# A change to a kernel

A Trainium2 kernel in raw Bass. Each change is traced through the code before it is run; then its result is given, and at the end why.

## The inputs

From the reference program:

~~~python
kernel_name = 'mk_flamingo_gated_d1_seqx_r4_f62d6f'
~~~

The reference program's inputs, by name, type and shape:

~~~text
x: float32 [16, 100, 512]
ctx_2048: float32 [16, 361, 512]
mask_BxS2_bf1: bool [16, 361]
g_xattn: float32 [1]
g_ffn: float32 [1]
L0_xattn_Wq: float32 [512, 512]
L0_xattn_Wk: float32 [512, 128]
L0_xattn_Wv: float32 [512, 128]
L0_xattn_Wo: float32 [512, 512]
L0_ffn_w_gate: float32 [2048, 512]
L0_ffn_w_up: float32 [2048, 512]
L0_ffn_w_down: float32 [512, 2048]
L0_ffn_ln_weight: float32 [2048]
~~~

## The kernel

This version passes the check below. Parts that the changes do not touch are left out, as marked.

~~~python
from contextlib import ExitStack
import concourse.bass as bass
from concourse import mybir
F32 = mybir.dt.float32
F32R = mybir.dt.float32r
BF16 = mybir.dt.bfloat16
U8 = mybir.dt.uint8
U16 = mybir.dt.uint16
ALU = mybir.AluOpType
ACT = mybir.ActivationFunctionType
AX_X = mybir.AxisListType.X
P = 128
B, SQ, D = 16, 100, 512
SK = 361
SKP = SK + 1
CT_BUFS = 3
G, HPG, DH = 4, 4, 32
H = G * HPG
HQ = HPG * SQ
C = D // P
CTW = C * SK + 1
F = 2048
FC = F // P
NJ = F // 512
T = B * SQ
NT, TAIL = T // P, T % P
KT = 121
KT_AT = [0, 120, 240]
KT_USED = [120, 120, 121]
UNITS = len(KT_AT) * G
PAIRS = H // 2
ROWS_S = 3 * DH + 5
ROWS = ROWS_S + 2
XG = 4
WCH = 3 * C
QCH = 1024
QN = WCH * F // QCH
MASKED = float(2 ** 100)
ROUND = float(1.5 * 2 ** 23)
MIDDLE = 2 ** 14
LN_EPS, Q_EPS, RMS_EPS = 1e-5, 1e-5, 1e-6
ABS_EARLY = 5
# ... lines 43 to 50 stand in the diff
O_TILES = (2, 3, 4, B)
BEHIND = {0: [("t", 2, 4)],
          1: [("t", 2, 5), ("turn", 1, 0), ("t", 2, 6)],
          2: [("t", 2, 7)],
          3: [("t", 2, 8), ("pv", 2, 0), ("t", 2, 9)],
          4: [],
          5: [("t", 2, 10), ("t", 2, 11), ("pv", 2, 1), ("t", 1, 0), ("t", 1, 1)],
          6: [],
          7: [("t", 1, 2), ("pv", 2, 2), ("t", 1, 3)]}
def flamingo_block(nc, x, ctx_t, mask, gates, wq, wk, wv, wo, w_ffn, ln_w, alibi_q, alibi_k, eye, out):
    base = (nc.sbuf_base + 31) // 32 * 32
    place = [base]
    def at(offset, name, shape, dt):
        return nc.alloc_sbuf_tensor_at(name, shape, dt, offset=offset)
    def size(shape, dt):
        n = 2 if dt == BF16 else 4
        for s in shape[1:]:
            n *= s
        return (n + 31) // 32 * 32
    def new(name, shape, dt):
        t = at(place[0], name, shape, dt)
        place[0] += size(shape, dt)
        return t
    def over(start, *specs):
        got = []
        for name, shape, dt in specs:
            got.append(at(start, name, shape, dt))
            start += size(shape, dt)
        return got, start
    ident = new("ident", [P, P], F32)
    small = new("small", [P, 224], F32)
    ones_keys = new("ones_keys", [P, DH], F32)
    ones_all = new("ones_all", [P, P], F32)
    r_w = place[0]
    w_q = new("w_q", [P, WCH, F], BF16)
    r_o = place[0]
    o_t = new("o_t", [P, HPG, T], F32)
    r_v = place[0]
    v_all = new("v_all", [KT, B, 3 * P], F32)
    r_c = place[0]
    ct = [new(f"ct{i}", [P, CTW], F32) for i in range(CT_BUFS)]
    cth0 = new("cth0", [P, CTW], F32R)
    ctl0 = new("ctl0", [P, CTW], F32R)
    wk_f = new("wk_f", [P, C, P], F32)
    wv_f = new("wv_f", [P, C, P], F32)
    wk_h = new("wk_h", [P, C, P], F32R)
    wk_l = new("wk_l", [P, C, P], F32R)
# ... lines 98 to 106 stand in the diff
    cth, ctl = [cth0, cth1], [ctl0, ctl1]
    end_a = place[0]
    (wq_f, wq_h, wq_l, xh1, abs_a0, abs_a1), e = over(
        r_w, ("wq_f", [P, C, D], F32), ("wq_h", [P, C, D], F32R), ("wq_l", [P, C, D], F32R),
        ("xh1", [P, C, HQ], F32R), ("abs_a0", [P, F], F32), ("abs_a1", [P, F], F32))
    assert e <= r_o
    (k_all,), e = over(r_w, ("k_all", [P, B, 2, SKP], F32R))
    assert e <= r_o
    qhl, e = over(r_o, *((f"qhl{i}", [P, XG, 2, HQ], F32R) for i in range(2)))
    assert e <= r_v
    abs_b = [over(r_o + i * size([P, XG, 2, HQ], F32R), (f"abs_b{i}", [P, F], F32))[0][0] for i in range(2)]
    abs_bufs = [abs_a0, abs_a1, *abs_b]
    (xl0, xl1, xt0), e = over(r_v, ("xl0", [P, C, HQ], F32R), ("xl1", [P, C, HQ], F32R), ("xt0", [SQ, XG, D], F32))
    assert e <= r_c
    (xh0, xt1), r_x = over(r_p, ("xh0", [P, C, HQ], F32R), ("xt1", [SQ, XG, D], F32))
    assert r_x <= end_a
    xh, xl = [xh0, xh1], [xl0, xl1]
    xt = [xt0, xt1]
    nm_q = new("nm_q", [SQ, 2 * H], F32R)
    nm_t = new("nm_t", [2 * H, SQ], F32R)
# ... lines 127 to 133 stand in the diff
    (mask_u, mask_r), e = over(e, ("mask_u", [B, SK], U8), ("mask_r", [B, SK], F32R))
# ... lines 135 to 150 stand in the diff
        ("ob0", [P, D], F32), ("ob1", [P, D], F32), ("sq_junk", [P, F // 2], F32),
        ("y_int", [P, F], BF16), ("lnw_halves", [P, F // 2], F32), ("yq_halves", [P, 8, P], BF16))
    assert e <= end_all
    xq = [xq0, xq1]
    xb, x1, silu_g, z, ob = [xb0, xb1], [x1_0, x1_1], [act0, act1], [z0, z1], [ob0, ob1]
    used = [0]
    def cols(n):
        used[0] += n
        assert used[0] <= small.shape[1]
        return small[:, used[0] - n:used[0]]
    gate_in, gate_t = cols(2), cols(2)
    minus_half, minus_round = cols(1), cols(1)
    round_mid, minus_mid = cols(1), cols(1)
    round_up = cols(1)
    bn6 = [cols(6 * XG) for _ in range(2)]
    mv = [cols(2 * XG) for _ in range(2)]
    var_eps = [cols(XG) for _ in range(2)]
    rstd = [cols(XG) for _ in range(2)]
    w_abs = cols(WCH)
    w_sum, w_mean, w_scale = cols(3), cols(3), cols(3)
    f_bn, f_mv, f_ve, f_rstd = cols(6), cols(2), cols(1), cols(1)
    f_am, f_amc, f_inv, f_s = cols(1), cols(1), cols(1), cols(1)
    f_cg, f_c, f_c2 = [cols(1), cols(1)], [cols(1), cols(1)], [cols(1), cols(1)]
    f_ssq, f_zmax = cols(2), cols(2)
    f_cc, f_var, f_r, f_f, f_zm, f_ym, f_yi = (cols(1) for _ in range(7))
    f_half = cols(2)
    f_qs, f_dq = [cols(1), cols(1)], [cols(1), cols(1)]
    w_g, w_u, w_dg = cols(1), cols(1), cols(1)
    q_scratch = nc.dram_tensor("q_scratch", [B, 2, P, HQ], F32, kind="Internal").ap()
    m_scratch = nc.dram_tensor("m_scratch", [B, SK], F32, kind="Internal").ap()
    x_rows = x.rearrange("b q d -> (b q) d")
    out_rows = out.rearrange("b q d -> (b q) d")
    ctx = ExitStack()
    with ctx:
        def psum(name, shape):
            return ctx.enter_context(nc.psum_tensor(name, shape, F32))
        def sem(name):
            return ctx.enter_context(nc.semaphore(name))
        bank = [psum(f"bank{i}", [P, 512]) for i in range(4)]
        wide = [psum(f"wide{i}", [P, 2, 512]) for i in range(2)]
        bank4 = [wide[0][:, 0, :], wide[0][:, 1, :], wide[1][:, 0, :], wide[1][:, 1, :]]
        pool_passed, dve_passed = sem("pool_passed"), sem("dve_passed")
        const_in = sem("const_in")
        wq_in, wkv_in = sem("wq_in"), sem("wkv_in")
        wo_in = sem("wo_in")
        consts_set = sem("consts_set")
# ... lines 197 to 203 stand in the diff
        wk_high, wk_low = sem("wk_high"), sem("wk_low")
        wo_high, wo_low = sem("wo_high"), sem("wo_low")
        x_in = [sem(f"x_in{i}") for i in range(2)]
        x_first = [sem(f"x_first{i}") for i in range(XG)]
        bn_done, mv_done, var_set, rstd_set = sem("bn_done"), sem("mv_done"), sem("var_set"), sem("rstd_set")
        xn_ready, xt_done = sem("xn_ready"), sem("xt_done")
        xh_ready, xl_ready = sem("xh_ready"), sem("xl_ready")
        q_done, qh_ready, ql_ready = sem("q_done"), sem("qh_ready"), sem("ql_ready")
        q_stored = [sem(f"q_stored{i}") for i in range(2)]
        abs_loaded = [sem(f"abs_loaded{i}") for i in range(4)]
        abs_done = sem("abs_done")
        wstat = sem("wstat")
        w_total = sem("w_total")
        w_scale_set = sem("w_scale_set")
        quant_loaded = [sem(f"quant_loaded{i}") for i in range(2)]
        quant_step, quant_done = sem("quant_step"), sem("quant_done")
        ct_in = [sem(f"ct_in{i}") for i in range(CT_BUFS)]
        cth_ready, ctl_ready = sem("cth_ready"), sem("ctl_ready")
        k_done, v_done, v_ready = sem("k_done"), sem("v_done"), sem("v_ready")
        kh_ready, kl_ready = sem("kh_ready"), sem("kl_ready")
        qk_in = [sem(f"qk_in{i}") for i in range(SLOTS)]
        s_done, s_maxed = sem("s_done"), sem("s_maxed")
        nm_split, nm_turned, nm_ready, nm_in = sem("nm_split"), sem("nm_turned"), sem("nm_ready"), sem("nm_in")
        st_done, exp_done = sem("st_done"), sem("exp_done")
# ... lines 228 to 235 left out
        xb_in = [sem(f"xb_in{i}") for i in range(2)]
        oh_ready, ol_ready, wo_done = sem("oh_ready"), sem("ol_ready"), sem("wo_done")
        x1_ready, ln_step, f_rstd_set = sem("x1_ready"), sem("ln_step"), sem("f_rstd_set")
        xd_ready, scale_step, scales_ready, c_ready = sem("xd_ready"), sem("scale_step"), sem("scales_ready"), sem("c_ready")
        ident_set = sem("ident_set")
        xq_rounded, first_turned, first_ready = sem("xq_rounded"), sem("first_turned"), sem("first_ready")
        x_whole, xq_turned = sem("x_whole"), sem("xq_turned")
        gu_done, silu_done, h_done = sem("gu_done"), sem("silu_done"), sem("h_done")
        sq_done, z_done, zmax_done = sem("sq_done"), sem("z_done"), sem("zmax_done")
        rms_step, rms_sum_set, rms_var_set, rms_set = sem("rms_step"), sem("rms_sum_set"), sem("rms_var_set"), sem("rms_set")
        qs_ready, dq_ready = sem("qs_ready"), sem("dq_ready")
        x1_kept = sem("x1_kept")
        y_rounded = sem("y_rounded")
        y_whole = [sem(f"y_whole{n}") for n in range(2)]
        y_turned = [sem(f"y_turned{n}") for n in range(2)]
        down_done, out_ready = sem("down_done"), sem("out_ready")
        out_stored = [sem(f"out_stored{i}") for i in range(2)]
        def pairs_loop(eng, first, count, step):
            with eng.Fori(0, count // 2) as i:
                for j in range(2):
                    step(i * 2 + (first + j), (first + j) % 2, i + (first + j) // 2)
        def abs_buffer(n):
            return n % 2 if n < ABS_EARLY else 2 + (n - ABS_EARLY) % 2
        def abs_count(n):
            return (n if n < ABS_EARLY else n - ABS_EARLY) // 2 + 1
# ... lines 261 to 267 stand in the diff
            pairs_loop(eng, 3, 6, step)
            for t, rows in ((9, (P, P, P)), (10, (P, P, TAIL)), (11, (P, P, 0))):
                step(t, t % 2, t // 2, *rows)
        block = ctx.enter_context(nc.Block())
        @block.sync
        def _(sp):
            def load_x(s):
                if s >= 2:
                    sp.wait_ge(xt_done, (s - 1) * C)
                sp.dma_start(xt[s % 2][:, :, :], x[s * XG:(s + 1) * XG].rearrange("b q d -> q b d")).then_inc(x_in[s % 2], 16)
            for k in range(XG):
                sp.dma_start(xt[0][:, k, :], x[k]).then_inc(x_first[k], 16)
            for dst, src in ((ident[:, :], eye), (gate_in, gates.rearrange("(a n) -> a n", a=1).broadcast_to([P, 2])),
                             (aq_f[96:101, :, :], alibi_q), (ak_f[96:103, :, :], alibi_k), (mask_u[:, :], mask)):
                sp.dma_start(dst, src).then_inc(const_in, 16)
            sp.dma_start(wq_f[:, :, :], wq).then_inc(wq_in, 16)
            load_x(1)
            for dst, src in ((wk_f, wk), (wv_f, wv)):
                for a in range(C):
                    sp.dma_start(dst[32 * a:32 * a + 32, :, :], src[:, a, :].rearrange("(i c) n -> i c n", c=C)).then_inc(wkv_in, 16)
            load_x(2)
            load_x(3)
            sp.wait_ge(mask_set, 1)
            sp.dma_start(m_scratch, mask_r[:, :].bitcast(F32)).then_inc(mask_stored, 16)
            def store_q(s):
                sp.wait_ge(qh_ready, (s + 1) * HPG)
                sp.wait_ge(ql_ready, (s + 1) * HPG)
                for k in range(XG):
                    sp.dma_start(q_scratch[s * XG + k].rearrange("t p n -> p t n"),
                                 qhl[s % 2][:, k, :, :].bitcast(F32)).then_inc(q_stored[s % 2], 16)
            def load_ct(b):
                if b >= CT_BUFS:
                    sp.wait_ge(v_done, b - CT_BUFS + 1)
                    sp.wait_ge(ctl_ready, b - CT_BUFS + 1)
                sp.dma_start(ct[b % CT_BUFS][:, 0:C * SK], ctx_t[b].rearrange("(p c) s -> p (c s)", p=P)).then_inc(ct_in[b % CT_BUFS], 16)
            for s in range(B // XG):
                store_q(s)
                if s == 0:
                    sp.wait_ge(pads_set, 1)
                if s < CT_BUFS:
                    load_ct(s)
            def store_max(b):
                sp.wait_ge(nm_ready, b + 1)
                for part in range(2):
                    sp.dma_start(qs[b % SLOTS][ROWS_S + part:ROWS_S + part + 1, :, :].bitcast(F32).rearrange("p g (h q) -> p (g h) q", h=HPG),
                                 nm_t[H * part:H * part + H, :].bitcast(F32)).then_inc(nm_in, 16)
            def load_qk(b):
                slot = b % SLOTS
                q, n = q_scratch[b:b + 1], "o t (d g) n -> (o t d) g n"
                for rows, src in ((qs[slot][0:2 * DH], q), (qs[slot][2 * DH:3 * DH], q[:, 0:1])):
                    sp.dma_start(rows.bitcast(F32), src.rearrange(n, g=G)).then_inc(qk_in[slot], 16)
# ... lines 319 to 327 stand in the diff
                if b + CT_BUFS < B:
                    load_ct(b + CT_BUFS)
                if b in QK_STEPS:
                    i = QK_STEPS[b]
                    if i == 0:
                        sp.wait_ge(mask_stored, 16)
                        sp.wait_ge(alibi_set, 6)
                        for k in range(2):
                            sp.wait_ge(q_stored[k], 16 * (B // 2))
# ... lines 337 to 350 stand in the diff
            def load_xb(t, par, rows=P):
                if not (isinstance(t, int) and t < 2):
                    sp.wait_ge(x1_ready, t - 1)
                for r in range(0, P, rows):
                    sp.dma_start(xb[par][r:r + rows, :], x_rows[bass.ds(t * P, rows)]).then_inc(xb_in[par], 16)
            for b in range(1, B + 1):
                attention_step(b)
                if b == 14:
                    sp.wait_ge(pv_done, 36)
                    load_xb(0, 0)
                    load_xb(1, 1)
            sp.wait_ge(quant_done, QN)
            sp.dma_start(lnw[:, :], ln_w.rearrange("(a n) -> a n", a=1).broadcast_to([P, F])).then_inc(lnw_in, 16)
            def store_out(t, par, rows=P):
                sp.wait_ge(out_ready, t + 1)
                sp.dma_start(out_rows[bass.ds(t * P, rows)], ob[par][0:rows, :]).then_inc(out_stored[par], 16)
            def turn_y(t, rows=P):
                if not (isinstance(t, int) and t == 0):
                    sp.wait_ge(down_done, t)
                for n in range(2):
                    sp.wait_ge(y_whole[n], t + 1)
                    sp.dma_start_transpose(yq[:, 8 * n:8 * n + 8, 0:rows],
                                           y_int[0:rows, F // 2 * n:F // 2 * (n + 1)]).then_inc(y_turned[n], 16)
            def turn_xq(t, rows=P):
# ... lines 375 to 377 left out
                sp.dma_start_transpose(xq[t % 2][:, :, 0:rows], x_int[0:rows, :]).then_inc(xq_turned, 16)
# ... lines 379 to 388 left out
                    load_xb(t + 3, (t + 3) % 2, P if t + 3 < NT else TAIL)
                if t == 1:
                    sp.wait_ge(pv_done, B * 3)
                    for i in range(2):
                        sp.dma_start(lnw_halves[64 * i:64 * i + 64, :],
                                     ln_w.rearrange("(a n) -> a n", a=2)[i:i + 1].broadcast_to([64, F // 2])).then_inc(halves_in, 16)
                store_out(t - 1, (t - 1) % 2)
                turn_y(t)
            turn_y_halves()
            store_out(NT - 1, 1)
            store_out(NT, 0, TAIL)
            sp.wait_ge(out_stored[0], 16 * 7)
            sp.wait_ge(out_stored[1], 16 * 6)
        @block.gpsimd
        def _(pool):
            def passed():
                pool.sem_inc(pool_passed, 1)
            def x_rstd(s, par, turn):
                pool.wait_ge(mv_done, (s + 1) * XG)
                passed()
                nc.gpsimd.tensor_scalar(var_eps[par][0:SQ, :], mv[par][0:SQ, 1:2 * XG:2], LN_EPS, None, ALU.add).then_inc(var_set, 1)
                pool.wait_ge(var_set, s + 1)
                nc.gpsimd.tensor_tensor(rstd[par][0:SQ, :], var_eps[par][0:SQ, :],
                                        minus_half[0:SQ, :].broadcast_to([SQ, XG]), ALU.pow).then_inc(rstd_set, 1)
# ... lines 413 to 423 stand in the diff
            def load_quant(n):
                nc.gpsimd.dma_start(quant_in[n % 2][:, :], w_ffn[n // 2, :, n % 2 * QCH:(n % 2 + 1) * QCH]).then_inc(quant_loaded[n % 2], 16)
            def quantise(n):
                buf = quant_in[n % 2][:, :]
                pool.wait_ge(quant_loaded[n % 2], (n // 2 + 1) * 16)
                nc.gpsimd.tensor_scalar(buf, buf, w_scale[:, n // 8:n // 8 + 1], ROUND, ALU.mult, ALU.add).then_inc(quant_step, 1)
                pool.wait_ge(quant_step, n * 2 + 1)
                nc.gpsimd.tensor_scalar(buf, buf, ROUND + 1.0, ROUND - 1.0, ALU.min, ALU.max).then_inc(quant_step, 1)
                pool.wait_ge(quant_step, n * 2 + 2)
                b = min((QUANT_BYTES * (n + 1) - 1) // STORED_K, B - 1)
                pool.wait_ge(qk_in[b % SLOTS], qk_count(b))
                nc.gpsimd.tensor_scalar(w_q[:, n // 2, n % 2 * QCH:(n % 2 + 1) * QCH], buf, -ROUND, 1.0, ALU.add, ALU.mult).then_inc(quant_done, 1)
                if n + 2 < QN:
                    pool.wait_ge(quant_done, n + 1)
# ... lines 438 to 444 stand in the diff
            def ln_rstd(t, rows=P):
                pool.wait_ge(ln_step, t * 2 + 2)
                passed()
                nc.gpsimd.tensor_scalar(f_ve[0:rows], f_mv[0:rows, 1:2], LN_EPS, None, ALU.add).then_inc(f_rstd_set, 1)
                pool.wait_ge(f_rstd_set, t * 2 + 1)
                nc.gpsimd.tensor_tensor(f_rstd[0:rows], f_ve[0:rows], minus_half[0:rows], ALU.pow).then_inc(f_rstd_set, 1)
            def o_low(t, rows=P):
                pool.wait_ge(oh_ready, t + 1)
                for r in range(0, P, rows):
                    op = nc.gpsimd.tensor_tensor(ol[:, :, r:r + rows], o_t[:, :, bass.ds(t * P, rows)], oh[:, :, r:r + rows].bitcast(F32),
                                                 ALU.subtract)
                op.then_inc(ol_ready, 1)
            def weigh(t, par, blocks, rows=P):
                for j in blocks:
                    if j == 0 and not (isinstance(t, int) and t < 2):
                        pool.wait_ge(y_whole[0], t - 1)
                        pool.wait_ge(y_whole[1], t - 1)
                    pool.wait_ge(h_done, t * NJ + (j + 1))
                    c = slice(512 * j, 512 * j + 512)
                    nc.gpsimd.tensor_tensor(z[par][0:rows, c], h[0:rows, c], lnw[0:rows, c], ALU.mult).then_inc(z_done, 1)
            def y_first(t, par, rows=P):
                pool.wait_ge(y_rounded, t * 2 + 1)
                if not (isinstance(t, int) and t == 0):
                    pool.wait_ge(y_turned[0], t * 16)
# ... lines 469 to 476 left out
            def keep_x1(t, par, turn, rows=P):
                pool.wait_ge(x1_ready, t + 1)
                if not (isinstance(t, int) and t < 2):
# ... lines 480 to 482 left out
            def ffn_step(t, par, turn, rows=P, ahead=P, ahead2=P):
                second = isinstance(t, int) and t == 1
                if second:
                    weigh(t, par, (0,), rows)
                if not (isinstance(t, int) and t == 0):
                    y_first(t - 1, 1 - par)
                if ahead and not (isinstance(t, int) and t == 0):
# ... lines 490 to 510 left out
        def _(act):
            def copy_high(dst, src, scale=1.0):
                return nc.scalar.activation(dst, src, ACT.Identity, scale=scale)
            def x_high(s):
                for c in range(C):
                    act.wait_ge(xt_done, s * C + (c + 1))
                    if c == 0 and s > 1:
                        act.wait_ge(q_done, (s - 1) * HPG)
                    copy_high(xh[s % 2][:, c, :], bank[c][:, 0:HQ]).then_inc(xh_ready, 1)
# ... lines 520 to 531 left out
            def q_high(s, heads):
                for h in heads:
                    act.wait_ge(q_done, s * HPG + (h + 1))
                    if h == 0 and s > 1:
                        act.wait_ge(q_stored[s % 2], 16 * XG * (s // 2))
                    copy_high(qhl[s % 2][:, :, 0, h * SQ:(h + 1) * SQ], bank4[h][:, 0:HQ].rearrange("p (b q) -> p b q", b=XG),
# ... lines 538 to 567 left out
            def ctx_step(b):
# ... lines 569 to 575 left out
                copy_high(k_all[:, b, 0, :], bank[b % 2][:, 0:SKP]).then_inc(kh_ready, 1)
# ... lines 577 to 582 left out
            def exps(b, *units):
                for j in units:
                    act.wait_ge(st_done, b * UNITS + (j + 1))
                    if j % G == 0 and b > 0:
                        act.wait_ge(pv_done, b * 3 - (2 - j // G))
                    nc.scalar.activation(p_t[:, j, :], bank[j % 2][0:KT, 0:HQ], ACT.Exp).then_inc(exp_done, 1)
# ... lines 589 to 593 left out
            def keep_pv(b):
                act.wait_ge(pv_done, b * 3 + 3)
                nc.scalar.activation(o_t[:, :, b * SQ:(b + 1) * SQ], bank[2][:, 0:HQ].rearrange("p (h q) -> p h q", h=HPG),
                                     ACT.Identity).then_inc(o_copied, 1)
            def keep_sums(b):
                if b > 0:
                    act.wait_ge(newton_step, b * 2 - 1)
                nc.scalar.activation(sum_kept[:, :], bank[3][:, 0:HQ], ACT.Identity).then_inc(o_copied, 1)
            def log_sums(b):
                act.wait_ge(o_copied, b * 2 + 2)
                if not (isinstance(b, int) and b == 0):
                    act.wait_ge(o_ready, b)
                nc.scalar.activation(log_sum[:, :], sum_kept[:, :], ACT.Ln).then_inc(log_ready, 1)
            def inverse_sums(b):
                act.wait_ge(log_ready, b + 1)
                nc.scalar.activation(inv_sum[:, :], log_sum[:, :], ACT.Exp, scale=-1.0).then_inc(inv_ready, 1)
            def o_high(t, rows=P):
                if isinstance(t, int) and t < 4:
                    act.wait_ge(o_ready, O_TILES[t])
                if not (isinstance(t, int) and t == 0):
                    act.wait_ge(wo_done, t)
                for r in range(0, P, rows):
                    op = copy_high(oh[:, :, r:r + rows], o_t[:, :, bass.ds(t * P, rows)])
                op.then_inc(oh_ready, 1)
            def xq_round(t, rows=P):
                act.wait_ge(scales_ready, t + 1)
                if isinstance(t, int) and t == 1:
                    act.wait_ge(first_turned, 1)
                elif not (isinstance(t, int) and t == 0):
                    act.wait_ge(x_whole, t - 1)
                nc.scalar.activation(xq_f[0:rows, :], xd[0:rows, :], ACT.Identity,
                                     bias=(round_mid if isinstance(t, int) and t == 0 else round_up)[0:rows],
                                     scale=f_s[0:rows]).then_inc(xq_rounded, 1)
            def xq_whole(t, rows=P):
                act.wait_ge(xq_rounded, t + 1)
                if not (isinstance(t, int) and t == 1):
                    act.wait_ge(xq_turned, (t - 1) * 16)
                nc.scalar.activation(x_int[0:rows, :], xq_f[0:rows, :], ACT.Identity, bias=minus_round[0:rows]).then_inc(x_whole, 1)
# ... lines 632 to 666 left out
            for b in range(1, B + 1):
                attention_step(b)
                if b == 9:
                    act.wait_ge(wo_in, 64)
                    copy_high(wo_h[:, :, :], wo_f[:, :, :]).then_inc(wo_high, 1)
# ... lines 672 to 675 left out
            def silu(t, par, j, rows=P):
# ... lines 677 to 679 left out
                if not (isinstance(t, int) and t == 0 and j < 2):
# ... lines 681 to 683 left out
            def square(t, n, rows):
                act.wait_ge(h_done, t * NJ + 2 * (n + 1))
                if not (isinstance(t, int) and t == 0 and n == 0):
                    act.wait_ge(sq_done, t * 2 + n)
                if n == 0 and not (isinstance(t, int) and t == 0):
# ... lines 689 to 697 left out
            def y_second(t, par, rows=P):
                act.wait_ge(y_rounded, t * 2 + 2)
                if not (isinstance(t, int) and t == 0):
# ... lines 701 to 704 left out
            def ffn_step(t, par, turn, rows=P, ahead=P, ahead2=P):
                behind = not (isinstance(t, int) and t == 0)
                second = isinstance(t, int) and t == 1
# ... lines 708 to 749 left out
        def _(dve):
# ... lines 751 to 757 left out
            nc.vector.memset(ct[0][:, C * SK:CTW], 0.0)
            nc.vector.memset(ct[1][:, C * SK:CTW], 0.0)
            nc.vector.memset(ct[2][:, C * SK:CTW], 0.0).then_inc(pads_set, 1)
# ... lines 761 to 775 left out
            def x_low(s):
                for c in range(C):
                    dve.wait_ge(xh_ready, s * C + c + 1)
                    nc.vector.tensor_tensor(xl[s % 2][:, c, :], bank[c][:, 0:HQ], xh[s % 2][:, c, :].bitcast(F32), ALU.subtract).then_inc(xl_ready, 1)
            def q_low(s, heads):
                for h in heads:
                    dve.wait_ge(qh_ready, s * HPG + h + 1)
                    nc.vector.scalar_tensor_tensor(
                        out=qhl[s % 2][:, :, 1, h * SQ:(h + 1) * SQ], in0=bank4[h][:, 0:HQ].rearrange("p (b q) -> p b q", b=XG),
                        scalar=float(DH) ** -0.5, in1=qhl[s % 2][:, :, 0, h * SQ:(h + 1) * SQ].bitcast(F32),
                        op0=ALU.mult, op1=ALU.subtract).then_inc(ql_ready, 1)
            def constant_rows(i):
                dve.wait_ge(const_in, 80)
                nc.vector.tensor_copy(qs[i][96:101, :, :], aq_f[96:101, :, :]).then_inc(alibi_set, 1)
                nc.vector.tensor_copy(ks[i][96:103, :, :], ak_f[96:103, :, :]).then_inc(alibi_set, 1)
# ... lines 791 to 817 left out
            def ctx_step(b):
# ... lines 819 to 821 left out
                nc.vector.tensor_tensor(k_all[:, b, 1, :], bank[b % 2][:, 0:SKP], k_all[:, b, 0, :].bitcast(F32), ALU.subtract).then_inc(kl_ready, 1)
# ... lines 823 to 825 left out
            def weight_scales():
                dve.wait_ge(w_total, 1)
                nc.vector.tensor_scalar(w_mean, wide[1][:, 1, 400:403], 1.0 / (D * F), Q_EPS, ALU.mult, ALU.max).then_inc(wstat, 1)
# ... lines 829 to 834 left out
            def largest_scores(b, u):
                dve.wait_ge(s_done, b * PAIRS + (u + 1))
                nc.vector.tensor_reduce(row_max[b % 2][:, 2 * u:2 * u + 2], wide[u % 2][0:SQ, :, 0:SK], AX_X, ALU.max).then_inc(s_maxed, 1)
# ... lines 838 to 845 left out
            def normalise(b, step):
                if step == 0:
                    dve.wait_ge(inv_ready, b + 1)
                    nc.vector.tensor_tensor(log_sum[:, :], sum_kept[:, :], inv_sum[:, :], ALU.mult).then_inc(newton_step, 1)
                elif step == 1:
                    dve.wait_ge(newton_step, b * 2 + 1)
                    nc.vector.scalar_tensor_tensor(out=log_sum[:, :], in0=log_sum[:, :], scalar=2.0, in1=inv_sum[:, :],
                                                   op0=ALU.subtract, op1=ALU.mult).then_inc(newton_step, 1)
                else:
                    dve.wait_ge(newton_step, b * 2 + 2)
                    o = o_t[:, :, bass.ds(b * SQ, SQ)]
                    nc.vector.scalar_tensor_tensor(out=o, in0=o, scalar=-1.0, in1=log_sum[:, :].rearrange("p (h q) -> p h q", h=HPG),
# ... lines 858 to 868 left out
            def normalise_last():
# ... lines 870 to 873 left out
                nc.vector.tensor_tensor(o, o, inv_sum[:, :].rearrange("p (h q) -> p h q", h=HPG), ALU.mult).then_inc(o_ready, 1)
# ... lines 875 to 877 left out
            for b in range(2, B):
# ... lines 879 to 884 left out
                if b == 10:
                    dve.wait_ge(wo_high, 1)
                    nc.vector.tensor_tensor(wo_l[:, :, :], wo_f[:, :, :], wo_h[:, :, :].bitcast(F32), ALU.subtract).then_inc(wo_low, 1)
            def residual(t, par, turn, rows=P):
                r = slice(0, rows)
                dve.wait_ge(wo_done, t + 1)
                dve.wait_ge(xb_in[par], turn * 16 + (32 if isinstance(t, int) and t == NT else 16))
                if not (isinstance(t, int) and t < 2):
                    dve.wait_ge(x1_kept, t - 1)
                product = wide[t][:, t, :] if isinstance(t, int) and t < 2 else bank[0][:, :]
# ... lines 895 to 903 left out
            def center(t, par, rows=P):
                r = slice(0, rows)
                dve.wait_ge(ln_step, t * 2 + 2)
                if not (isinstance(t, int) and t == 0):
                    dve.wait_ge(xq_rounded, t)
                nc.vector.tensor_scalar(xd[r, :], x1[par][r, :], f_mv[r, 0:1], None, ALU.subtract).then_inc(xd_ready, 1)
            def xd_largest(t, rows=P):
                r = slice(0, rows)
                dve.wait_ge(xd_ready, t + 1)
                nc.vector.tensor_reduce(f_am[r], xd[r, :], AX_X, ALU.max, apply_absolute_value=True).then_inc(scale_step, 1)
            def xq_scales(t, par, rows=P):
                r = slice(0, rows)
                dve.wait_ge(f_rstd_set, t * 2 + 2)
                dve.wait_ge(scale_step, t * 3 + 1)
                nc.vector.tensor_scalar(f_amc[r], f_am[r], f_rstd[r], Q_EPS, ALU.mult, ALU.max).then_inc(scale_step, 1)
                dve.wait_ge(scale_step, t * 3 + 2)
                nc.vector.reciprocal(f_inv[r], f_amc[r]).then_inc(scale_step, 1)
                nc.vector.tensor_scalar(f_cg[par][r], f_amc[r], w_g[r], None, ALU.mult).then_inc(c_ready, 1)
                dve.wait_ge(scale_step, t * 3 + 3)
                nc.vector.tensor_scalar(f_s[r], f_inv[r], f_rstd[r], 127.0, ALU.mult, ALU.mult).then_inc(scales_ready, 1)
            def h_factors(t, par, rows=P):
                r = slice(0, rows)
                nc.vector.tensor_scalar(f_c[par][r], f_amc[r], w_u[r], None, ALU.mult).then_inc(c_ready, 1)
                dve.wait_ge(c_ready, t * 3 + 2)
                nc.vector.tensor_scalar(f_c2[par][r], f_c[par][r], f_c[par][r], 1.0 / F, ALU.mult, ALU.mult).then_inc(c_ready, 1)
# ... lines 929 to 935 stand in the diff
            def largest(t, par, n, rows=P):
                r = slice(0, rows)
                dve.wait_ge(z_done, t * NJ + 2 * (n + 1))
                nc.vector.tensor_reduce(f_zmax[r, n:n + 1], z[par][r, F // 2 * n:F // 2 * (n + 1)], AX_X, ALU.max,
                                        apply_absolute_value=True).then_inc(zmax_done, 1)
            def mean_square(t, par, rows=P):
                r = slice(0, rows)
                dve.wait_ge(sq_done, t * 2 + 2)
                dve.wait_ge(c_ready, t * 3 + 3)
                nc.vector.tensor_scalar(f_cc[r], f_ssq[r, 0:1], f_ssq[r, 1:2], f_c2[par][r], ALU.add, ALU.mult).then_inc(rms_sum_set, 1)
            def whole_largest(t, rows=P):
                r = slice(0, rows)
                dve.wait_ge(zmax_done, t * 2 + 2)
                nc.vector.tensor_reduce(f_zm[r], f_zmax[r], AX_X, ALU.max).then_inc(rms_step, 1)
            def h_scales(t, par, rows=P):
                r = slice(0, rows)
                n = t * 4
                dve.wait_ge(rms_set, t + 1)
                nc.vector.tensor_scalar(f_f[r], f_r[r], f_c[par][r], None, ALU.mult).then_inc(rms_step, 1)
                dve.wait_ge(rms_step, n + 2)
                nc.vector.tensor_scalar(f_ym[r], f_zm[r], f_f[r], Q_EPS, ALU.mult, ALU.max).then_inc(rms_step, 1)
                dve.wait_ge(rms_step, n + 3)
                nc.vector.reciprocal(f_yi[r], f_ym[r]).then_inc(rms_step, 1)
                nc.vector.tensor_scalar(f_dq[par][r], f_ym[r], w_dg[r], None, ALU.mult).then_inc(dq_ready, 1)
# ... lines 960 to 967 left out
            def ffn_step(t, par, turn, rows=P, ahead=P, ahead2=P):
                first = isinstance(t, int) and t == 0
                second = isinstance(t, int) and t == 1
# ... lines 971 to 973 left out
                if ahead and not first:
                    residual(t + 1, 1 - par, (t + 1) // 2 if isinstance(t, int) else turn + par, ahead)
# ... lines 976 to 996 left out
                if not (isinstance(t, int) and t == 0):
# ... lines 998 to 1000 left out
            nc.vector.tensor_copy(ident_b[:, :], ident[:, :]).then_inc(ident_set, 1)
# ... lines 1002 to 1053 left out
        def _(pe):
# ... lines 1055 to 1071 left out
            def project_q(s, heads):
# ... lines 1073 to 1075 left out
                for h in heads:
                    if s > 0:
                        pe.wait_ge(ql_ready, HPG * (s - 1) + h + 1)
                    cs = slice(h * P, (h + 1) * P)
                    three_pass(bank4[h][:, 0:HQ], [((wq_h[:, c, cs], wq_l[:, c, cs]), (xh[s % 2][:, c, :], xl[s % 2][:, c, :]))
# ... lines 1081 to 1088 left out
            def ctx_step(b):
# ... lines 1090 to 1093 left out
                for kt, k0 in enumerate(KT_AT):
                    for c in range(C):
                        mm = nc.tensor.matmul(bank[2 + b % 2][0:KT, kt * P:(kt + 1) * P], tile[:, c * SK + k0:c * SK + k0 + KT],
# ... lines 1097 to 1099 left out
                if b >= 2:
                    pe.wait_ge(kl_ready, b - 1)
                three_pass(bank[b % 2][:, 0:SKP], [((wk_h[:, c, :], wk_l[:, c, :]),
                                                    (cth[b % 2][:, c * SK:c * SK + SKP], ctl[b % 2][:, c * SK:c * SK + SKP]))
# ... lines 1104 to 1108 left out
            def scores(b, u):
                if u == 0:
                    pe.wait_ge(qk_in[b % SLOTS], qk_count(b))
# ... lines 1112 to 1117 left out
                for k in range(2):
                    g, h = divmod(2 * u + k, HPG)
                    mm = nc.tensor.matmul(wide[u % 2][0:SQ, k, 0:SKP], qs[b % SLOTS][0:ROWS_S, g, h * SQ:(h + 1) * SQ],
                                          ks[b % SLOTS][0:ROWS_S, g, :], start=True, stop=True)
                mm.then_inc(s_done, 1)
            def scores_t(b, j):
                kt, g = divmod(j, G)
                if j == 0:
                    pe.wait_ge(nm_in, b * 32 + 32)
                    if b == 0:
                        pe.wait_ge(v_ready, B)
                        pe.wait_ge(kl_ready, B)
                if b > 0 or j > 1:
                    pe.wait_ge(exp_done, b * UNITS + (j - 1))
                nc.tensor.matmul(bank[j % 2][0:KT, 0:HQ], ks[b % SLOTS][:, g, KT_AT[kt]:KT_AT[kt] + KT], qs[b % SLOTS][:, g, :],
                                 start=True, stop=True).then_inc(st_done, 1)
            def values_and_sums(b, kt):
                n = KT_USED[kt]
                pe.wait_ge(exp_done, b * UNITS + G * (kt + 1))
# ... lines 1137 to 1140 left out
                for g in range(G):
                    nc.tensor.matmul(bank[2][32 * g:32 * g + 32, 0:HQ], v_all[0:n, b, kt * P + DH * g:kt * P + DH * (g + 1)],
                                     p_t[0:n, kt * G + g, :], start=(kt == 0), stop=(kt == 2), tile_position=(0, 32 * g))
                for g in range(G):
                    mm = nc.tensor.matmul(bank[3][32 * g:32 * g + 32, 0:HQ], ones_keys[0:n, :], p_t[0:n, kt * G + g, :],
# ... lines 1146 to 1152 left out
            def behind(b, u):
                for kind, old, n in BEHIND[u]:
# ... lines 1155 to 1158 left out
                    elif kind == "pv":
                        values_and_sums(b - old, n)
                    elif b > old:
# ... lines 1162 to 1164 left out
            for b in range(B):
# ... lines 1166 to 1168 left out
                if b in SCORES_AT:
                    new, first = SCORES_AT[b]
                    for u in range(first, first + 2):
                        scores(new, u)
# ... lines 1173 to 1180 left out
            def attention_out(t, rows=P):
                pe.wait_ge(ol_ready, t + 1)
                if isinstance(t, int) and t == 0:
                    pe.wait_ge(wo_low, 1)
                    pe.wait_ge(s_maxed, B * PAIRS)
                elif isinstance(t, int) and t == 1:
# ... lines 1187 to 1189 left out
                dst = wide[t][:, t, :] if isinstance(t, int) and t < 2 else bank[0][:, :]
                three_pass(dst[0:rows, :], [((oh[:, h, 0:rows], ol[:, h, 0:rows]), (wo_h[:, h, :], wo_l[:, h, :]))
                                                for h in range(HPG)]).then_inc(wo_done, 1)
            def first_turn_xq():
# ... lines 1194 to 1197 left out
                low = xq_f[:, :].bitcast(BF16)
                for c in range(C):
                    mm = nc.tensor.transpose(dst[:, c * P:(c + 1) * P], low[:, 2 * c * P:2 * (c + 1) * P:2], ident_b[:, :])
                mm.then_inc(first_turned, 1)
            def gate_up(t, par, blocks, rows=P):
                for j in blocks:
                    if j == 0 and isinstance(t, int) and t == 0:
                        pe.wait_ge(first_ready, 1)
                    elif j == 0:
                        pe.wait_ge(xq_turned, t * 16)
                    if not (isinstance(t, int) and t == 0 and j < 2):
# ... lines 1209 to 1214 left out
            def down(t, n, rows=P):
                if n == 0 and not (isinstance(t, int) and t == 0):
                    pe.wait_ge(out_ready, t)
                pe.wait_ge(y_turned[n], t * 16 + 16)
                for k in range(8 * n, 8 * n + 8):
                    mm = nc.tensor.matmul(bank[1][0:rows, :], yq[:, k, 0:rows], w_q[:, 2 * C + k // 4, (k % 4) * D:(k % 4 + 1) * D],
# ... lines 1221 to 1223 left out
            def ffn_step(t, par, turn, rows=P, ahead=P, ahead2=P):
                behind = not (isinstance(t, int) and t == 0)
                second = isinstance(t, int) and t == 1
# ... lines 1227 to 1276 left out
            def down_halves():
                pe.wait_ge(out_ready, NT)
                pe.wait_ge(halves_turned, 16)
                for k in range(8):
                    for i in range(2):
                        f = 8 * i + k
                        mm = nc.tensor.matmul(bank[1][0:TAIL, :], yq_halves[:, k, 64 * i:64 * i + 64],
                                              w_q[:, 2 * C + f // 4, (f % 4) * D:(f % 4 + 1) * D],
# ... lines 1285 to 1293 left out
def _constants():
# ... lines 1295 to 1301 left out
    keys = np.zeros((1, SKP), np.float32)
    keys[0, :SK] = np.arange(SK)
    one, none = np.ones_like(keys), np.zeros_like(keys)
    rows_k = np.repeat(np.stack([keys, keys, one, one, none, one, one]), G, 1)
    return rows_q.reshape(5, G, HQ), rows_k.reshape(7, G, SKP), np.eye(P, dtype=np.float32)
def kernel(x, ctx_2048, mask_BxS2_bf1, g_xattn, g_ffn, L0_xattn_Wq, L0_xattn_Wk, L0_xattn_Wv, L0_xattn_Wo,
# ... lines 1308 to 1314 left out
    wq = by_chunk(L0_xattn_Wq).reshape(P, C, G, HPG, DH).transpose(0, 1, 3, 4, 2).reshape(P, C, D)
    wo = np.asarray(L0_xattn_Wo).reshape(G, HPG, DH, D).transpose(0, 2, 1, 3).reshape(P, HPG, D)
    gate_up = [np.asarray(w).T.reshape(C, P, F) for w in (L0_ffn_w_gate, L0_ffn_w_up)]
    down = np.asarray(L0_ffn_w_down).T.reshape(C, C, P, D).transpose(0, 2, 1, 3).reshape(C, P, F)
    alibi_q, alibi_k, eye = _constants()
    given = {
# ... lines 1321 to 1324 left out
        "wq": wq, "wk": by_chunk(L0_xattn_Wk).reshape(P, C, G, DH).transpose(0, 1, 3, 2).reshape(P, C, P), "wv": by_chunk(L0_xattn_Wv), "wo": wo,
# ... lines 1326 to 1332 left out
    out = nc.dram_tensor("out", (B, SQ, D), F32, kind="ExternalOutput").ap()
# ... lines 1334 to 1336 left out
~~~

## The check

Each version is built for the chip and then run in the instruction-level simulator with its race detector on. The run must end, and the outputs must be finite and agree with the reference within bounds. A version can fail by a data race, a semaphore race, a deadlock, NaN or inf, wrong values, a read of memory that it has not written, or a refusal by the build. The simulator fills memory that was never written with NaN and refuses most reads of bytes that still belong to an earlier tile.

## Change 1, to the kernel above

~~~diff
--- before.py
+++ after.py
@@ -43,8 +43,8 @@
 ABS_AT = {2: 5, 4: 6, 6: 7, 8: 8, 10: 9, 12: 10, 14: 11}
 SCORES_AT = {8 + i: (i // 4, 2 * (i % 4)) for i in range(8)}
 QK_STEPS = {5: 0, 9: 1, 13: 2}
-SLOTS = 4
-LATE_SLOT = 3
+SLOTS = 5
+EARLY_SLOTS = 3
 STORED_K = 2 * SKP * 4
 QUANT_BYTES = QCH * 2
 NORMALISE_BEHIND = {3: (0, 1), 5: (2,)}
@@ -98,9 +98,10 @@
     r_i = place[0]
     quant_in = [new(f"quant_in{i}", [P, QCH], F32) for i in range(2)]
     r_a = place[0]
-    (qs_late, ks_late), r_wo = over(r_c, ("qs_late", [ROWS, G, HQ], F32R), ("ks_late", [ROWS, G, SKP], F32R))
-    qs = [qs_late if i == LATE_SLOT else new(f"qs{i}", [ROWS, G, HQ], F32R) for i in range(SLOTS)]
-    ks = [ks_late if i == LATE_SLOT else new(f"ks{i}", [ROWS, G, SKP], F32R) for i in range(SLOTS)]
+    (qs3, ks3, qs4, log_sum), r_wo = over(r_c, ("qs3", [ROWS, G, HQ], F32R), ("ks3", [ROWS, G, SKP], F32R),
+                                          ("qs4", [ROWS, G, HQ], F32R), ("log_sum", [P, HQ], F32))
+    qs = [new(f"qs{i}", [ROWS, G, HQ], F32R) for i in range(EARLY_SLOTS)] + [qs3, qs4]
+    ks = [new(f"ks{i}", [ROWS, G, SKP], F32R) for i in range(EARLY_SLOTS)] + [ks3]
     r_p = place[0]
     p_t = new("p_t", [KT, UNITS, HQ], F32)
     (cth1, ctl1), e = over(r_p, ("cth1", [P, CTW], F32R), ("ctl1", [P, CTW], F32R))
@@ -127,7 +128,7 @@
     row_max = [new(f"row_max{i}", [SQ, H], F32) for i in range(2)]
     inv_sum = new("inv_sum", [P, HQ], F32)
     sum_kept = new("sum_kept", [P, HQ], F32)
-    log_sum = new("log_sum", [P, HQ], F32)
+    ks.append(new("ks4", [ROWS, G, SKP], F32R))
     assert place[0] <= nc.sbuf_usable_end
     end_all = place[0]
     (aq_f,), e = over(r_x, ("aq_f", [ROWS, G, HQ], F32))
@@ -135,16 +136,15 @@
     assert e <= end_all
     (ak_f,), e = over(r_i, ("ak_f", [ROWS, G, SKP], F32))
     assert e <= r_a
-    (wo_f, wo_h, wo_l), e = over(
-        r_wo, ("wo_f", [P, HPG, D], F32), ("wo_h", [P, HPG, D], F32R), ("wo_l", [P, HPG, D], F32R))
+    (wo_l, wo_h), e = over(r_wo, ("wo_l", [P, HPG, D], F32R), ("wo_h", [P, HPG, D], F32R))
     assert e <= r_i
-    (oh, ol), e = over(r_wo, ("oh", [P, HPG, P], F32R), ("ol", [P, HPG, P], F32R))
+    (wo_f,), e = over(r_wo, ("wo_f", [P, HPG, D], F32))
     (lnw,), e = over(r_i, ("lnw", [P, F], F32))
     assert e <= r_a
-    (xb0, xb1, x1_0, x1_1, xd, xq_f, xq0, xq1, x_int, act0, act1, ident_b), e = over(
-        r_v, ("xb0", [P, D], F32), ("xb1", [P, D], F32), ("x1_0", [P, D], F32), ("x1_1", [P, D], F32),
-        ("xd", [P, D], F32), ("xq_f", [P, D], F32), ("xq0", [P, C, P], BF16), ("xq1", [P, C, P], BF16), ("x_int", [P, D], BF16), ("act0", [P, 512], F32),
-        ("act1", [P, 512], F32), ("ident_b", [P, P], BF16))
+    (oh, ol, xb0, xb1, x1_0, x1_1, xd, xq_f, xq0, ident_b, act0, act1, xq1, x_int), e = over(
+        r_v, ("oh", [P, HPG, P], F32R), ("ol", [P, HPG, P], F32R), ("xb0", [P, D], F32), ("xb1", [P, D], F32),
+        ("x1_0", [P, D], F32), ("x1_1", [P, D], F32), ("xd", [P, D], F32), ("xq_f", [P, D], F32), ("xq0", [P, C, P], BF16),
+        ("ident_b", [P, P], BF16), ("act0", [P, 512], F32), ("act1", [P, 512], F32), ("xq1", [P, C, P], BF16), ("x_int", [P, D], BF16))
     assert e <= r_c
     (h, z0, z1, yq, ob0, ob1, sq_junk, y_int, lnw_halves, yq_halves), e = over(
         r_a, ("h", [P, F], F32), ("z0", [P, F], F32), ("z1", [P, F], F32), ("yq", [P, FC, P], BF16),
@@ -197,7 +197,6 @@
         pads_set = sem("pads_set")
         gate_done = sem("gate_done")
         alibi_set = sem("alibi_set")
-        late_set = sem("late_set")
         mask_set = sem("mask_set")
         mask_stored = sem("mask_stored")
         wq_high, wq_low = sem("wq_high"), sem("wq_low")
@@ -261,7 +260,7 @@
         def turned_at(b):
             return wide[1][0:2 * H, 0, 400:400 + SQ] if b == 0 else bank[2][0:2 * H, 400:400 + SQ]
         def qk_count(b):
-            return 96 * (b // SLOTS + 1)
+            return 96 * (b // SLOTS + 1) + (64 if b % SLOTS >= EARLY_SLOTS else 0)
         def ffn_steps(eng, step):
             for t in range(3):
                 step(t, t % 2, t // 2)
@@ -319,9 +318,11 @@
                 for third, part in enumerate((0, 0, 1)):
                     sp.dma_start(ks[slot][DH * third:DH * (third + 1)].bitcast(F32),
                                  k_all[:, b, part, :].bitcast(F32)).then_inc(qk_in[slot], 16)
-                if b == LATE_SLOT:
-                    store_max(1)
-                    sp.wait_ge(late_set, 2)
+                if EARLY_SLOTS <= b < SLOTS:
+                    for rows, src in ((qs[slot][96:101, :, :], qs[0][96:101, :, :]), (ks[slot][96:100, :, :], ks[0][96:100, :, :]),
+                                      (ks[slot][101:103, :, :], ks[0][101:103, :, :]),
+                                      (ks[slot][100:101, :, SK:SKP], ks[0][100:101, :, SK:SKP])):
+                        sp.dma_start(rows.bitcast(F32), src.bitcast(F32)).then_inc(qk_in[slot], 16)
                 sp.dma_start(ks[slot][100:101, :, 0:SK].bitcast(F32),
                              m_scratch[b:b + 1].rearrange("(o g) n -> o g n", g=1).broadcast_to([1, G, SK])).then_inc(qk_in[slot], 16)
             for b in range(B):
@@ -337,14 +338,12 @@
                     sp.wait_ge(kl_ready, i + 1)
                     load_qk(i)
             def attention_step(b):
+                store_max(b - 1)
                 if b == 1:
-                    store_max(0)
                     sp.wait_ge(kl_ready, B)
-                    load_qk(LATE_SLOT)
-                elif b > 2:
-                    store_max(b - 1)
-                if 2 <= b < B - 2:
-                    sp.wait_ge(st_done, (b - 1) * UNITS)
+                if b >= 3:
+                    sp.wait_ge(st_done, (b - 2) * UNITS)
+                if b < B - 2:
                     load_qk(b + 2)
                 if 5 <= b <= 8:
                     sp.dma_start(wo_f[:, b - 5, :], wo[:, b - 5, :]).then_inc(wo_in, 16)
@@ -413,11 +412,6 @@
             pool.wait_ge(consts_set, 1)
             for s in range(B // XG):
                 x_rstd(s, s % 2, s // 2)
-            def late_rows():
-                pool.wait_ge(kl_ready, B)
-                nc.gpsimd.tensor_copy(qs_late[96:101, :, :], qs[0][96:101, :, :]).then_inc(late_set, 1)
-                nc.gpsimd.tensor_copy(ks_late[96:103, :, :], ks[0][96:103, :, :]).then_inc(late_set, 1)
-                pool.wait_ge(late_set, 2)
             pool.wait_ge(rstd_set, B // XG)
             pool.wait_ge(alibi_set, 6)
             pool.wait_ge(v_done, B - 2)
@@ -438,7 +432,6 @@
                     load_quant(n + 2)
             load_quant(0)
             load_quant(1)
-            late_rows()
             pool.wait_ge(w_scale_set, 1)
             for n in range(QN):
                 quantise(n)
@@ -929,7 +922,9 @@
             def by_up(t, j, rows=P):
                 r = slice(0, rows)
                 dve.wait_ge(silu_done, t * NJ + (j + 1))
-                if j == 0 and not (isinstance(t, int) and t == 0):
+                if j == 0 and isinstance(t, int) and t == 0:
+                    dve.wait_ge(st_done, B * UNITS)
+                elif j == 0:
                     dve.wait_ge(z_done, t * NJ)
                     dve.wait_ge(sq_done, t * 2)
                 nc.vector.tensor_tensor(h[r, 512 * j:512 * j + 512], silu_g[j % 2][r, :], wide[j % 2][r, 1, :], ALU.mult).then_inc(h_done, 1)
~~~

### Trace

**Step 1. The hunks.**
- Constants: `SLOTS` 4→5, `LATE_SLOT` replaced by `EARLY_SLOTS = 3`.
- `qs3`, `ks3`, `qs4` and `log_sum` now lie from `r_c`. `ks4` is a new tail buffer where `log_sum` was.
- `wo_l` and `wo_h` follow `log_sum`, with `wo_f` on `wo_l`'s bytes. `oh` and `ol` move to `r_v`, and the rest of that group shifts and is reordered.
- `late_set` and Pool's `late_rows()` are removed.
- `qk_count` adds 64 for slots 3 and 4. `load_qk` copies constant rows by four DMAs for batches 3 and 4.
- `attention_step` on SP: `store_max(b-1)` every step, and `load_qk(b+2)` behind `st_done (b-2)*UNITS`.
- `by_up(0,0)` gains `dve.wait_ge(st_done, B * UNITS)`.

**Step 2. Does the build still have room?** In bytes per partition:
- The four constants take 512+896+128+512 = 2048. `w_q` 49152 → 51200. `o_t` 25600 → 76800 (`r_v`). `v_all` 24576 → 101376 (`r_c`).
- `ct`, `cth0` and `ctl0` take 5×5792 and the four weights 8192, so `r_i` = 138528. `quant_in` 8192 gives `r_a` = 146720.
- Three `qs` (19200) and three `ks` (17376) give `r_p` = 183296. `p_t` 19200 → 202496.
- `nm_q` 128, `nm_t` 416, `row_max` 128, `inv_sum` and `sum_kept` 3200 → 206368. `ks4` 5792 → 212160.

The Trainium skill's SBUF page gives about 208 KiB usable, 212992. That leaves several hundred bytes, less whatever rounding the base needs. It fits, tightly.

**Step 3. Overlay ends.** From `r_c`: `qs3` 0–6400, `ks3` –12192, `qs4` –18592, `log_sum` –20192, `wo_l`/`wo_f` –28384, `wo_h` –36576. The limit is 37152. The `r_v` group ends at 23808 of 24576. Both asserts hold.

**Step 4. Are the bytes under slots 3 and 4 dead when loaded?** `qs3`, `ks3` and `qs4` cover `ct0..2` and the front of `cth0`. SP at b=1 runs `sp.wait_ge(kl_ready, B)` before `load_qk(3)`; `load_qk(4)` follows at b=2. The last `kl_ready` needs the last K product, which PE issues after the V matmuls of the same step, and the skill's tensor page says matmuls complete in program order. The split copies of `ct` feed those K products. `log_sum` is first written by ACT after `pv_done`, and PE passed `kl_ready, B` in `scores_t(0,0)`. These reuses are ordered.

**Step 5. Are all rows of slots 3 and 4 written?** `qs` rows 0–95 come from two DMAs, 96–100 by the copy and 101–102 by `store_max`. `ks` rows 0–95 come from three DMAs, 96–99 and 101–102 by copies, row 100 column 361 by a copy and columns 0–360 from `m_scratch`. Nothing is missing. The sources in slot 0 were set before `sp.wait_ge(alibi_set, 6)`. Does `load_qk(5)` overwrite a source still being copied? It writes rows 0–95 and row 100 columns 0–360, while the copy reads column 361. `store_max(0)` writes `qs0` rows 101–102 and the copy reads 96–100. The bytes are disjoint, though row 100 interleaves, so an exact detector stays silent.

**Step 6. Counts.** An ordinary load gives (2+3+1)×16 = 96, and a first late load adds 4×16 = 64. `qk_count(3)` = 160, `qk_count(8)` = 256, `qk_count(13)` = 352, `qk_count(15)` = 384. All match. Can the next load's increments fill a wait? Batch b+5 is issued only after `st_done` of batch b, which needed the full earlier count. No partial fill exists.

**Step 7. Slot reuse.** At b=3, `st_done >= 12` means batch 0 is finished, and `load_qk(5)` fills slot 0. At b=8, 72 means batches 0–5, and `load_qk(10)` refills slot 0 last used by 5. At b=13, 132 means batches 0–10, and batch 15 takes slot 0 from 10. `store_max(b-1)` targets the slot of batch b-6, already covered by an earlier wait.

**Step 8. Deadlock on SP?** Step b waits `nm_ready >= b`, then batch b-3's transposed scores. `BEHIND` places old-by-two units beside the newer scores, so batch b-3 needs only loads up to b-1. `load_qk(b+2)` is one step earlier than its use needs. Removing `store_max(1)` from inside the late load is matched by the call at b=2. The PE loop's exact offsets are left out.

**Step 9. Quantising over `k_all`.** One batch is 2896 bytes, one chunk 2048. n=0,1,2,3,4,5 wait for batches 0,1,2,2,3,4; n=23 is capped at 15. Batches advance by at most one, so none is skipped. Pool's removed `late_rows` carried `kl_ready, B`; the `qk_in` wait implies k_all's own batch was ready, and SP loads batch 3 only after all. Chunks 0–2 wait on batches 0–2, which SP loads behind `kl_ready, i + 1`. They touch bytes only up to 6144, inside batches 0–2, so later K writes are untouched. Batch 2's own bytes reach 8688.

**Step 10. `wo_f` and `wo_l` on one address.** ACT copies `wo_f` to `wo_h`, and DVE waits `wo_high` before subtracting. Input and output coincide exactly element by element; the skill gives `tensor_tensor` no two-port mode, and the overlap hazard it describes is for a partial overlap of single-source ops. `wo_f` has no later printed reader. Loads begin at b=5, after `kl_ready, B`, so `ctl0`, `wk_*` and `wv_f` are dead.

**Step 11. The new `r_v` order over live `v_all`.** Batch b holds 1536b to 1536(b+1). `pv_done, 36` frees batches 0–11, up to 18432. `xb`, `x1`, `xd`, `xq_f`, `xq0` (–17408) and `ident_b` (–17664) lie inside that. `ident_b` formerly lay at 19456, in batch 12, so its demand has fallen. `oh`/`ol` end at 4096, in batch 2; `O_TILES[0]` is 2, so batch 2 rests on ACT's place after the exps of later batches, whose waits cover its `pv_done`. `act0` reaches batch 12, `act1` and `xq1` batch 14, `x_int` 23808 in batch 15. `x_int` and `xq1` are first written for t=1. Whether ACT waited for pv 14 before `silu(0,1)` lies in omitted tail lines. `square(0,·)` already writes `sq_junk`, whose last 288 bytes lie on `p_t`, which pv reads.

**Step 12. FFN buffers over slot 0.** Batch 15 now sits in slot 0, whose `qs0` lies under `h` (146720–154912). `z1` and `yq` overlap `ks0` (165920–171712). The added `st_done, 192` precedes the first `h` write; `z` and `yq` follow through `h_done`. Could it hang? It needs only PE's `scores_t(15)`. If those precede `gate_up(0, 2)` in PE's stream, it closes; that tail is omitted, though `bank[0]` as the later product bank agrees with it.

**Step 13. Weighing.** No fault follows from printed lines. The riskiest new access is `h` over batch 15's `qs0`, closed by `dve.wait_ge(st_done, B * UNITS)`. The residue is `act1` over batch 14's values and the few hundred spare bytes. The forecast is a pass.

Verdict before the run: it passes the check (chance of passing: 79 in 100).

### Result

The version was refused by the build.

~~~text
ValueError: Your last dimension for ks3_68 ap.ap=[[1448, 1], [362, 4]] isn't contiguous! This results in O(n) DMAs for 1 element each. Fix or silence with `dma_start(..., allow_slow_non_contiguous=True)` or `with nc.allow_non_contiguous_dma(reason=...)`, which add [1, 1] padding
  line 271, in flamingo_block: @block.sync
  line 356, in _: attention_step(b)
  line 347, in attention_step: load_qk(b + 2)
  line 325, in load_qk: sp.dma_start(rows.bitcast(F32), src.bitcast(F32)).then_inc(qk_in[slot], 16)
~~~

## Trying a fix

The build names `ks3` and the pattern `[[1448, 1], [362, 4]]`. 1448 is `G * SKP`, one row of the slot, and 362 is `SKP`. The fourth copy that the change added to `load_qk` takes `ks[slot][100:101, :, SK:SKP]`: one partition and four single words, 362 apart. It is first reached at b=1 through `load_qk(3)`, and `load_qk(4)` repeats it. A repair by DMA, without the allowance that the message offers, must give column 361 a finite value through contiguous runs. `largest_scores` stops at column 360, as do `scores_t`'s keys, so any finite value serves. Copying all of `ks[0]` row 100 would meet the mask load and `load_qk(5)`. The mask load of batches 3 and 4 can instead take 362 consecutive words of `m_scratch`; the last is the next batch's first mask word. The other copies have whole rows.

~~~diff
--- before.py
+++ after.py
@@ -261,5 +261,5 @@
             return wide[1][0:2 * H, 0, 400:400 + SQ] if b == 0 else bank[2][0:2 * H, 400:400 + SQ]
         def qk_count(b):
-            return 96 * (b // SLOTS + 1) + (64 if b % SLOTS >= EARLY_SLOTS else 0)
+            return 96 * (b // SLOTS + 1) + (48 if b % SLOTS >= EARLY_SLOTS else 0)
         def ffn_steps(eng, step):
             for t in range(3):
@@ -321,9 +321,10 @@
                 if EARLY_SLOTS <= b < SLOTS:
                     for rows, src in ((qs[slot][96:101, :, :], qs[0][96:101, :, :]), (ks[slot][96:100, :, :], ks[0][96:100, :, :]),
-                                      (ks[slot][101:103, :, :], ks[0][101:103, :, :]),
-                                      (ks[slot][100:101, :, SK:SKP], ks[0][100:101, :, SK:SKP])):
+                                      (ks[slot][101:103, :, :], ks[0][101:103, :, :])):
                         sp.dma_start(rows.bitcast(F32), src.bitcast(F32)).then_inc(qk_in[slot], 16)
-                sp.dma_start(ks[slot][100:101, :, 0:SK].bitcast(F32),
-                             m_scratch[b:b + 1].rearrange("(o g) n -> o g n", g=1).broadcast_to([1, G, SK])).then_inc(qk_in[slot], 16)
+                n = SKP if EARLY_SLOTS <= b < SLOTS else SK
+                sp.dma_start(ks[slot][100:101, :, 0:n].bitcast(F32),
+                             m_scratch.rearrange("b n -> (b n)")[b * SK:b * SK + n].rearrange("(o g n) -> o g n", o=1, g=1)
+                             .broadcast_to([1, G, n])).then_inc(qk_in[slot], 16)
             for b in range(B):
                 if b + CT_BUFS < B:
~~~

Every run is now 361 or 362 contiguous words. A first late load makes nine DMAs, 144 increments, which `qk_count` matches with its 48. Batch 4 reads `m_scratch` only to word 1805 of 5776, stored before `mask_stored`. Column 361 stays written for batches 8, 9 and later. The new risks are the flattened pattern's build and a second fault in the moved buffers, which no run has yet tested. A pass is more likely than not. Chance of passing: 72 in 100.

The patched version passed the check.

The run confirms that the refusal is gone and that the moved buffers behind it pass the check; the patched version was not run on a chip. The patch cures the fault with no added wait, one DMA fewer per first late load and no overlap given up. Column 361 of `ks3` and `ks4` now holds a mask word, not a copied constant. "Every run is now 361 or 362 contiguous words" is false of the load as a whole: the three remaining row copies have whole rows, `G * HQ` = 1600 words in `qs` and `G * SKP` = 1448 words in `ks`. It holds for the destination runs of the mask load.

## Why change 1 failed

In this raw Bass kernel a DMA whose last dimension is not contiguous is refused unless explicitly allowed; the rule comes from the message. The Trainium skill's DMA page gives the reason: such a pattern lowers to one descriptor per element. Before the change, Pool's `late_rows()` filled these rows with `tensor_copy`, over the whole of `ks_late[96:103, :, :]`, so no DMA touched column 361 alone.

On a chip. The build refuses this version, so no program exists and nothing reaches a chip.

The trace in hindsight. Step 5 visited the place and passed over the fault; what it says of the bytes is true. It noted "row 100 column 361 by a copy" and concluded "Nothing is missing", asking only which bytes are written, whether their sources are set and whether they collide. Whether the builder accepts the copy's access pattern was never asked. Step 6 likewise counted this DMA as an ordinary 16.

The printed code was enough to raise the doubt: `SKP = SK + 1` makes the slice one column wide, and the shape `[ROWS, G, SKP]` spaces the groups a whole `SKP` apart. Steps 2 and 3 put the refusal question to space alone, and step 13 ranked overlays and spare bytes as the residue without any doubt about a DMA pattern, and its forecast of a pass was wrong. The byte sums of steps 2 and 3 and the chunk-to-batch figures of step 9 hold, and the patched version keeps them. The counts of step 6 fit the failing version's code; the patched version needs 16 less for slots 3 and 4.

To carry over. When a DMA in a raw Bass kernel is narrowed to a slice across several groups of a partition's row, write out its step and count pairs with size-one dimensions dropped, and check that the last one has step 1, unless the DMA is explicitly allowed to be non-contiguous. A one-column slice across several groups fails this even though it moves only a few elements.
